# A change to a kernel

A Trainium2 kernel in raw Bass. Each change is traced through the code before it is run; then its result is given, and at the end why.

## The inputs

From the reference program:

~~~python
kernel_name = 'mk_flamingo_gated_d4_seqx_r8_c490f4'
~~~

The reference program's inputs, by name, type and shape:

~~~text
x: float32 [4, 256, 128]
ctx_1024: float32 [4, 256, 128]
g_xattn: float32 [4]
g_ffn: float32 [4]
L0_xattn_Wq: float32 [128, 128]
L0_xattn_bq: float32 [128]
L0_xattn_Wk: float32 [128, 128]
L0_xattn_bk: float32 [128]
L0_xattn_Wv: float32 [128, 128]
L0_xattn_bv: float32 [128]
L0_xattn_Wo: float32 [128, 128]
L0_xattn_bo: float32 [128]
L0_ffn_gate_w: float32 [8, 128]
L0_ffn_we_gate: float32 [8, 128, 128]
L0_ffn_we_up: float32 [8, 128, 128]
L0_ffn_we_down: float32 [8, 128, 128]
L0_ffn_ws_gate: float32 [256, 128]
L0_ffn_ws_up: float32 [256, 128]
L0_ffn_ws_down: float32 [128, 256]
L1_xattn_ptb_gamma: float32 [128]
L1_xattn_W_fused: float32 [128, 2176]
L1_xattn_W_attn_out: float32 [1024, 128]
L1_xattn_W_ff_out: float32 [512, 128]
L1_xattn_ca_gamma: float32 [128]
L1_xattn_ca_ctx_gamma: float32 [128]
L1_xattn_W_q: float32 [128, 1024]
L1_xattn_W_kv: float32 [128, 128]
L1_xattn_W_out: float32 [1024, 128]
L1_ffn_gate_w: float32 [16, 128]
L1_ffn_w1: float32 [16, 128, 512]
L1_ffn_w2: float32 [16, 512, 128]
L2_xattn_Wq: float32 [128, 128]
L2_xattn_bq: float32 [128]
L2_xattn_Wk: float32 [128, 128]
L2_xattn_bk: float32 [128]
L2_xattn_Wv: float32 [128, 128]
L2_xattn_bv: float32 [128]
L2_ffn_gate_w: float32 [8, 128]
L2_ffn_expert_bias: float32 [8]
L2_ffn_w_up: float32 [8, 176, 128]
L2_ffn_w_down: float32 [8, 128, 176]
L2_ffn_shared_w_up: float32 [176, 128]
L2_ffn_shared_w_down: float32 [128, 176]
L3_xattn_Wq: float32 [128, 128]
L3_xattn_bq: float32 [128]
L3_xattn_Wk: float32 [128, 128]
L3_xattn_bk: float32 [128]
L3_xattn_Wv: float32 [128, 128]
L3_xattn_bv: float32 [128]
L3_xattn_Wo: float32 [128, 128]
L3_xattn_bo: float32 [128]
L3_xattn_rel_key_table: float32 [257, 8]
L3_xattn_rel_value_table: float32 [257, 8]
L3_ffn_ln1_w: float32 [128]
L3_ffn_ln2_w: float32 [128]
L3_ffn_wqkv: float32 [192, 128]
L3_ffn_wo: float32 [128, 128]
L3_ffn_gate_w: float32 [8, 128]
L3_ffn_w13: float32 [8, 512, 128]
L3_ffn_w2: float32 [8, 128, 256]
~~~

## The kernel

This version passes the check below. Parts that the changes do not touch are left out, as marked.

~~~python
from contextlib import ExitStack
import numpy as np
import concourse.bass as bass
from concourse import mybir
F32 = mybir.dt.float32
BF16 = mybir.dt.bfloat16
U32 = mybir.dt.uint32
ALU = mybir.AluOpType
ACT = mybir.ActivationFunctionType
X = mybir.AxisListType.X
B, S, D = 4, 256, 128
N = B * S
P = 128
NT = N // P
HALF = 512
H = 16
HD = D // H
DH = 64
# ... lines 19 to 26 left out
UNITS = 8
NEG = -3.0e38
STAGES = 8
def half(i):
    return slice(HALF * i, HALF * (i + 1))
def tile(t):
    return slice(P * t, P * (t + 1))
class Counted:
    def __init__(self, sem, past):
        self.sem, self.past = sem, past
def until(eng, counted, n):
    eng.wait_ge(counted.sem, n + counted.past)
class Attention:
    def __init__(self, sems, totals, width, causal, iters, units, staged_by, projected_by):
        self.width, self.causal, self.iters, self.units = width, causal, iters, units
        self.per_group = 4 if width == HD else 1
        self.groups = units // self.per_group
        self.staged_by = staged_by
        def counted(what, per_iteration):
            c = Counted(sems[what], totals.get(what, 0))
            totals[what] = c.past + per_iteration * iters
            return c
        self.staged = counted("staged", staged_by)
# ... lines 50 to 52 left out
        self.exped = counted("exped", units)
        self.turned = [counted(f"turned{c}", self.count(c, units)) for c in range(2)]
# ... lines 55 to 63 stand in the diff
        return 1 if self.causal and self.qt(u) == 0 else 2
    def count(self, c, u):
        return sum(1 for v in range(u) if c < self.key_tiles(v))
    def ends_group(self, u):
        return u >= 0 and (u + 1) % self.per_group == 0
def wait_count(eng, sem, per, it, n):
    if isinstance(it, int):
        if per * it + n > 0:
            until(eng, sem, per * it + n)
    elif n > 0:
        until(eng, sem, it * per + n)
def build(nc, a, out):
    ctx = ExitStack()
    with ctx:
        def sb(name, shape, dt=F32):
            return ctx.enter_context(nc.sbuf_tensor(name, shape, dt))
        def sem(name):
            return ctx.enter_context(nc.semaphore(name))
        ps = ctx.enter_context(nc.psum_tensor("ps", [P, 8, HALF], F32))
# ... lines 83 to 85 left out
        h1T = sb("h1T", [P, N])
        sq = sb("sq", [P, N])
        xc = sb("xc", [P, N])
# ... lines 89 to 100 stand in the diff
        rope = sb("rope", [P, 4, S])
        gates = sb("gates", [P, 8])
        iota = sb("iota", [P, SLOTS])
# ... lines 104 to 113 stand in the diff
        WA1 = 8 * D
        w1 = sb("w1", [P, 8 * D + D + DH + 8 * D + 8 * D + D + DH + 8 * D])
        up2 = sb("up2", [P, E2, HID2], BF16)
        dn2 = sb("dn2", [P, E2, 2, D], BF16)
        arena = sb("arena", [P, 2 * E1 * FF1])
        q_all = sb("q_all", [P, N])
# ... lines 120 to 131 stand in the diff
        lg2 = sb("lg2", [P, NT, E1])
        small = sb("small", [P, 8, NT])
# ... lines 134 to 140 left out
        a_sb = prob[:, 1, :, :].rearrange("p j k -> p (j k)").rearrange("p (i n) -> p i n", i=2)
# ... lines 142 to 153 left out
        loads = {
# ... lines 155 to 166 left out
            "e1b": [(arena[:, E1 * FF1:], a["e1"][:, E1 * FF1:])],
            "w2": [(w2x[:, :, :], a["w2x"]), (w3x[:, :, :], a["w3x"])],
# ... lines 169 to 175 stand in the diff
        }
        C_BQ0, C_BQR0, C_BK0, C_BKR0, C_BO0, C_PTB, C_CA, C_CTX, C_BQ2, C_BK2, C_BQ3, C_BK3, C_BO3, C_LN1, C_LN2 = range(15)
        def col(i):
            return cols[:, i:i + 1]
# ... lines 180 to 234 left out
        def scores(pe, A, it, u):
            wait_count(pe, A.exped, A.units, it, max(0, u - 1))
            for jp in range(2):
                o = ps[:, sc_bank(u, 2 * jp), :].rearrange("p (j k) -> p j k", j=2)
                last = A.score(jp, it, u, o, A.key_tiles(u) * P)
            last.then_inc(A.scored.sem, 1)
        def turn(pe, A, it, u):
            until(pe, A.exped, it * A.units + u + 1)
            for c in range(A.key_tiles(u)):
                wait_count(pe, A.moved[c], A.count(c, A.units), it, A.count(c, u))
                for j in range(4):
                    last = nc.tensor.transpose(ps[:, 4 + c, tile(j)], prob[:, u % 2, j, tile(c)], ident[:, :])
                last.then_inc(A.turned[c].sem, 1)
        def weigh(pe, A, it, u):
# ... lines 249 to 288 stand in the diff
            else:
# ... lines 290 to 293 left out
        def attn_dve(v, A):
            def maxima(it, u):
                until(v, A.scored, it * A.units + u + 1)
                b0 = sc_bank(u, 0)
                s = ps[:, b0:b0 + 2, :].rearrange("p b (j k) -> p (b j) k", j=2)[:, :, 0:A.key_tiles(u) * P]
                nc.vector.tensor_reduce(negmax[:, u % 2, :], s, X, ALU.max, negate=True).then_inc(A.maxed.sem, 1)
            def move(it, u):
# ... lines 301 to 328 stand in the diff
            else:
# ... lines 330 to 333 left out
        def attn_act(act, A):
            def exps(it, u):
                until(act, A.maxed, it * A.units + u + 1)
# ... lines 337 to 345 stand in the diff
                    return
# ... lines 347 to 369 stand in the diff
            else:
# ... lines 371 to 373 left out
                    A.after_act(act, it)
# ... lines 375 to 386 stand in the diff
            A.probT = lambda it, u, c, j: probT[:, u % 2, c, tile(j)]
# ... lines 388 to 395 stand in the diff
                                        km[32 * g:32 * g + 32, 2 * jp:2 * jp + 2, 0:nk], start=True, stop=True)
                if causal:
                    last = nc.tensor.matmul(o[:, :, nk - P:nk], identb[:, :],
                                            causalb[:, :].unsqueeze(1).broadcast_to([P, 2, P]),
                                            start=False, stop=True, skip_group_check=True)
                return last
            def stage(v, it):
                cols_ = bass.ds(it * S, S)
                nc.vector.tensor_copy(q_st[:, 0, :], q_all[:, cols_]).then_inc(A.staged.sem, 1)
# ... lines 405 to 421 stand in the diff
                src = hT if w < 2 or qk_from_h else other
                for i in range(2):
                    if w == 0:
                        wait_h(pe, i)
                    nc.tensor.matmul(ps[:, 2 * w + i, :], wt[:, w, :], src[:, half(i)], start=True, stop=True).then_inc(done, 1)
# ... lines 427 to 440 left out
        def l0_attn_pe(pe):
            norm_pe(pe, 0, 0, xT, x_ready(0))
            pe.wait_ge(ld["w0"], 16)
            rope_pe(pe, w0, 0, ctxT, norm_ready(0), q0, False)
            pe.wait_ge(k0, 4)
            for t in range(NT):
# ... lines 447 to 467 stand in the diff
                y = tmp
            nc.vector.scalar_tensor_tensor(xT[:, half(i)], y, gates[:, gate:gate + 1], xT[:, half(i)],
                                           ALU.mult, ALU.add).then_inc(x_done, 1)
        def l0_attn_dve(v):
# ... lines 472 to 478 left out
            nc.vector.tensor_copy(causalb[:, :], causal[:, :]).then_inc(made, 1)
            norm_dve(v, 0, 0, xT, hT, None)
# ... lines 481 to 492 stand in the diff
            act.wait_ge(made, 1)
# ... lines 494 to 516 left out
        def choose(v, src, e, ks):
            for t in range(NT):
                ins = nc.vector.max(top8[:, t, :], src[:, t, 0:e])
# ... lines 520 to 604 left out
        def l0_ffn_dve(v):
# ... lines 606 to 620 left out
            for i in range(2):
                v.wait_ge(M0.downed, M0.counted + len(M0.units))
                residual(v, 1, i, ps[:, i, :], 1, None, None)
        WB = 8 * P + P + DH + 8 * P
# ... lines 625 to 631 stand in the diff
                for c in range(9):
                    src = q_src if c < 8 else k_src
# ... lines 634 to 639 stand in the diff
                                            DH ** -0.5, None, ALU.mult).then_inc(A.staged.sem, 1)
# ... lines 641 to 647 left out
            def score(jp, it, u, o, nk):
                for s in range(2):
                    r = slice(DH * jp, DH * jp + DH)
                    last = nc.tensor.matmul(o[:, s, 0:nk], q_st[r, 2 * (u % 4) + s, tile(A.qt(u))], km[r, 0, 0:nk],
                                            start=True, stop=True)
                    if causal:
                        last = nc.tensor.matmul(o[:, s, nk - P:nk], identb[:, :], causalb[:, :],
# ... lines 655 to 661 stand in the diff
        A1b = wide(False, WB, hT, cT)
        v1 = [[sem(f"L1{x}_v"), sem(f"L1{x}_v_done"), sem(f"L1{x}_o")] for x in "ab"]
        y1 = sem("L1_y")
        def wide_pe(pe, A, base, v_src, s):
            for t in range(NT):
# ... lines 667 to 675 stand in the diff
                    mm = nc.tensor.matmul(ps[:, i, :], w, big[:, c, half(i)], start=(c == 0), stop=(c == 7))
# ... lines 677 to 698 left out
        def l1_attn_dve(v):
# ... lines 700 to 703 left out
            v.wait_ge(M1.downed, M1.counted + len(M1.units))
            for i in range(2):
                nc.vector.tensor_tensor(h1T[:, half(i)], h1T[:, half(i)], ps[:, i, :], ALU.add).then_inc(y1, 1)
            values_dve(v, None, v1[0][0], v1[0][1], 1, DH)
            attn_dve(v, A1a)
            v.wait_ge(y1, 2)
            for i in range(2):
                v.wait_ge(v1[0][2], i + 1)
                nc.vector.tensor_tensor(h1T[:, half(i)], h1T[:, half(i)], ps[:, i, :], ALU.add).then_inc(y1, 1)
            norm_dve(v, 5, 5, h1T, hT, col(C_CA))
            values_dve(v, None, v1[1][0], v1[1][1], 1, DH)
            attn_dve(v, A1b)
            for i in range(2):
                v.wait_ge(v1[1][2], i + 1)
                residual(v, 2, i, ps[:, i, :], 2, None, None)
        r1 = [sem(f"R1_{x}") for x in ("logits", "shifted", "exped", "chosen", "ranked", "ready")]
        f1 = {x: sem(f"F1_{x}") for x in ("turned", "tokens", "spread", "spread_sb", "hot", "sent", "gathered",
# ... lines 721 to 836 left out
        a2 = {x: sem(f"A2_{x}") for x in ("proj", "q", "prod", "kext", "vals", "vtok", "vext", "scored", "maxed",
                                          "exped", "turned", "moved", "weighed", "mixed", "outturned")}
# ... lines 839 to 844 left out
        def l2_attn_pe(pe):
# ... lines 846 to 865 left out
            def scores(t):
                if t >= 2:
                    pe.wait_ge(a2["exped"], t - 1)
                nc.tensor.matmul(ps[:, t % 2, 0:S], q_all[:, tile(t)], k_all[:, S * (t // 2):S * (t // 2) + S],
                                 start=True, stop=True)
# ... lines 871 to 877 stand in the diff
                    scores(t + 1)
                pe.wait_ge(a2["exped"], t + 1)
                if t >= 2:
                    pe.wait_ge(a2["moved"], t - 1)
# ... lines 882 to 894 left out
        def l2_attn_act(act):
# ... lines 896 to 899 left out
            for t in range(NT):
# ... lines 901 to 903 left out
                nc.scalar.activation(prob2[:, t % 2, 0:S + 1], ps[:, t % 2, 0:S + 1], ACT.Exp, bias=negmax[:, t % 2, 0:1],
                                     accum_out=rsum[:, t % 2, 0:1]).then_inc(a2["exped"], 1)
        def l2_attn_dve(v):
# ... lines 907 to 915 left out
            for w, dst in enumerate((v_tok, v_ext)):
                for i in range(2):
                    v.wait_ge(a2["vals"], 2 * w + i + 1)
                    nc.vector.tensor_tensor(dst[:, 4 * i:4 * i + 4, :], ps[:, (6, 0)[w] + i, :].rearrange("p (t n) -> p t n", t=4),
                                            bv[:, 1:2, :].broadcast_to([P, 4, D]), ALU.add).then_inc(a2[("vtok", "vext")[w]], 1)
            v.wait_ge(a2["vtok"], 2)
            def mix(t):
# ... lines 923 to 929 stand in the diff
                nc.vector.tensor_scalar(o, o, rsum[:, t % 2, 1:2], None, ALU.mult).then_inc(a2["mixed"], 1)
            for t in range(NT):
                v.wait_ge(a2["scored"], t + 1)
                nc.vector.tensor_reduce(negmax[:, t % 2, 0:1], ps[:, t % 2, 0:S + 1], X, ALU.max, negate=True).then_inc(a2["maxed"], 1)
# ... lines 934 to 972 left out
            def spread(n):
                e, i = n // 2, n % 2
                if n >= 2:
                    pe.wait_ge(f2["scale"], n - 1)
                for t in range(4):
                    mm = nc.tensor.matmul(ps[:, 6 + n % 2, tile(t)], comb[:, 4 * i + t, e:e + 1].broadcast_to([P, P]),
                                          ident[:, :], start=True, stop=True)
                mm.then_inc(f2["up"], 1)
# ... lines 981 to 1038 left out
        def l2_ffn_dve(v):
# ... lines 1040 to 1058 left out
            for n in range(n2):
# ... lines 1060 to 1063 left out
                for c in range(2):
                    m = widths[c]
                    v.wait_ge(f2["relu"], 2 * n + c + 1)
                    nc.vector.tensor_tensor(hq[n % 2][c][0:m, :], hr[n % 2][c][0:m, :], hr[n % 2][c][0:m, :],
                                            ALU.mult).then_inc(f2["square"], 1)
            v.wait_ge(f2["summed"], n2)
# ... lines 1070 to 1076 stand in the diff
        relv = w1[:, 0:2 * S * HD].rearrange("p (c q d) -> p c q d", c=2, q=S)
# ... lines 1078 to 1084 stand in the diff
                                    km_all[32 * g:32 * g + 32, 2 * jp:2 * jp + 2, S * b:S * b + S],
                                    start=True, stop=True)
            for s in range(2):
                for c in range(2):
                    last = nc.tensor.matmul(o[:, s, tile(c)], rel[:, c, H * b + 4 * g + 2 * jp + s, :], ident[:, :],
                                            start=False, stop=True, skip_group_check=True)
# ... lines 1091 to 1098 stand in the diff
        A3x.output = lambda it, g: att[:, S * g + P * it:S * g + P * it + P]
        def rel_scores_pe(pe, it):
            pe.wait_ge(a3["spreadq"], 16 * 64 * (it + 1))
            for o in range(16):
                for c in range(2):
# ... lines 1104 to 1106 left out
                    for q8 in range(8):
                        q = 8 * o + q8
                        r = slice(32 * (q // 32), 32 * (q // 32) + HD)
                        m = P * c - (P * it + q) + S - 1
                        mm = nc.tensor.matmul(ps[:, n % 8, q8:HALF:8], relk[r, m:m + P], qd[r, :, q % 32],
# ... lines 1112 to 1117 stand in the diff
                eng.wait_ge(a3["rk"], n + 1)
                if n:
                    eng.wait_ge(a3["rk_sb"], n)
                copy(rel[:, c, :, 8 * o:8 * o + 8], ps[:, n % 8, :].rearrange("p (h q) -> p h q", q=8)).then_inc(a3["rk_sb"], 1)
        def rel_values_pe(pe, it):
# ... lines 1123 to 1132 left out
            mm.then_inc(a3["rt"], 1)
            pe.wait_ge(a3["rn"], it + 1)
# ... lines 1135 to 1140 stand in the diff
        def rel_values_dve(v, it):
            for i in range(2):
                v.wait_ge(a3["rv"], 2 * it + i + 1)
                nc.vector.tensor_copy(rv_sb[0:64, half(i)], ps[0:64, i, :]).then_inc(a3["rv_sb"], 1)
            v.wait_ge(a3["rt"], it + 1)
            until(v, A3x.inverted, 4 * (it + 1))
            for b in range(B):
                ins = nc.vector.tensor_tensor(
                    rn_sb[:, tile(b)].rearrange("p (h d) -> p h d", d=HD),
                    ps[:, 2, :].rearrange("p (d b h) -> p b h d", d=HD, b=B)[:, b, :, :],
# ... lines 1151 to 1161 stand in the diff
            norm_pe(pe, 9, 9, xT, x_ready(6))
            for w, src in enumerate((hT, ctxT)):
                for i in range(2):
                    if w == 0:
                        pe.wait_ge(n_out, 19 + i)
                    nc.tensor.matmul(ps[:, 2 * w + i, :], w3x[:, w, :], src[:, half(i)], start=True, stop=True).then_inc(a3["proj"], 1)
            pe.wait_ge(a3["q"], 2)
# ... lines 1169 to 1179 stand in the diff
                v.wait_ge(a3["proj"], 1 + i)
                nc.vector.tensor_scalar(q_all[:, half(i)], ps[:, i, :], col(C_BQ3), HD ** -0.5, ALU.add, ALU.mult).then_inc(a3["q"], 1)
            for i in range(2):
                v.wait_ge(a3["proj"], 3 + i)
                for j in range(4):
                    nc.vector.tensor_scalar(km_all[:, j, half(i)], ps[:, 2 + i, :], col(C_BK3), hmask[:, j:j + 1],
# ... lines 1186 to 1194 stand in the diff
        def l3_attn_sp(sp):
            for it in range(2):
                if it == 0:
                    sp.wait_ge(a3["q"], 2)
                else:
                    sp.wait_ge(a3["rk"], 32)
                for h in range(H):
                    for c in range(4):
                        src = q_all[HD * h:HD * h + HD, :].rearrange("p (b s) -> p b s", b=B)[:, :, P * it + 32 * c:P * it + 32 * c + 32]
# ... lines 1204 to 1211 stand in the diff
            norm_pe(pe, 10, 10, xT, x_ready(7))
            norm_pe(pe, 11, None, h1T, None)
            pe.wait_ge(ld["w3"], 16)
            rope_pe(pe, w3f[:, 0:4 * D].rearrange("p (w n) -> p w n", w=4), 0, None, norm_ready(11), s3["qk"], True)
            pe.wait_ge(s3["qk_done"], 4)
            for t in range(NT):
                mm = nc.tensor.matmul(ps[:, t // 4, (t % 4) * P:(t % 4) * P + 32], hT[:, tile(t)], w3f[:, 4 * D:4 * D + 32],
# ... lines 1219 to 1227 stand in the diff
                pe.wait_ge(ld["m3"], 16)
                pe.wait_ge(r3[3], 1)
# ... lines 1230 to 1237 left out
        def l3_ffn_dve(v):
            norm_dve(v, 10, 10, xT, h1T, None)
            norm_dve(v, 11, None, h1T, hT, col(C_LN1))
# ... lines 1241 to 1251 stand in the diff
            link(v, nc.vector.tensor_tensor(small[:, 3, :], top8[:, :, 0], top8[:, :, 1], ALU.add))
            link(v, nc.vector.reciprocal(small[:, 4, :], small[:, 3, :]))
# ... lines 1254 to 1309 left out
_TURN = [8 * (e // 8) + (e % 8 + 4) % 8 for e in range(D)]
# ... lines 1311 to 1331 left out
def kernel(**inputs):
# ... lines 1333 to 1336 left out
    zero = np.zeros(D, np.float32)
# ... lines 1338 to 1345 stand in the diff
        w["L2_xattn_bq"], w["L2_xattn_bk"], w["L3_xattn_bq"], w["L3_xattn_bk"], w["L3_xattn_bo"],
# ... lines 1347 to 1364 left out
    parts = [np.stack([ff[:, HALF + P * e:HALF + P * e + P], ff[:, P * e:P * e + P],
# ... lines 1366 to 1375 left out
    sd = np.zeros((2, P, D), np.float32)
# ... lines 1377 to 1389 stand in the diff
    c["m3"] = m3.transpose(4, 0, 1, 2, 3).reshape(P, -1)
# ... lines 1391 to 1400 left out
~~~

## The check

Each version is built for the chip and then run in the instruction-level simulator with its race detector on. The run must end, and the outputs must be finite and agree with the reference within bounds. A version can fail by a data race, a semaphore race, a deadlock, NaN or inf, wrong values, a read of memory that it has not written, or a refusal by the build. The simulator fills memory that was never written with NaN and refuses most reads of bytes that still belong to an earlier tile.

## Change 1, to the kernel above

~~~diff
--- before.py
+++ after.py
@@ -55,9 +55,13 @@
         self.moved = [counted(f"moved{c}", self.count(c, units)) for c in range(2)]
         self.weighed = counted("weighed", units)
         self.inverted = counted("inverted", self.groups)
+        self.widened = counted("widened", self.groups)
+        self.spread = counted("spread", self.groups)
+        self.spread_sb = counted("spread_sb", self.groups)
         self.normed = counted("normed", self.groups)
-        self.outturned = counted("outturned", self.groups)
-        self.stored = counted("stored", self.groups)
+        outs = self.groups if width == HD else 0
+        self.outed = counted("outed", outs)
+        self.stored = counted("stored", outs)
     def qt(self, u):
         return u // 4 % 2
     def key_tiles(self, u):
@@ -89,12 +93,10 @@
         ident = sb("ident", [P, P])
         identb = sb("identb", [P, P], BF16)
         meaner = sb("meaner", [P, P])
-        before = sb("before", [P, P])
         beforeb = sb("beforeb", [P, P], BF16)
-        ones = sb("ones", [P, P])
+        ones = sb("ones", [P, 1])
         onesb = sb("onesb", [P, P], BF16)
         zerob = sb("zerob", [P, HALF], BF16)
-        causal = sb("causal", [P, P])
         causalb = sb("causalb", [P, P], BF16)
         cols = sb("cols", [P, 32])
         hmask = sb("hmask", [P, 4])
@@ -104,10 +106,10 @@
         iota_e = sb("iota_e", [P, E1])
         slot_of = sb("slot_of", [P, E1])
         eps = sb("eps", [P, 1])
-        w0 = sb("w0", [P, 6, D])
+        w0 = sb("w0", [P, 9, D])
         bv = sb("bv", [P, 3, D])
         w2x = sb("w2x", [P, 3, D])
-        w3x = sb("w3x", [P, 4, D])
+        w3x = sb("w3x", [P, 8, D])
         gw = sb("gw", [P, E0 + E1 + E2 + E3])
         ebias = sb("ebias", [P, E2])
         mA = sb("mA", [P, 48 * D])
@@ -120,12 +122,16 @@
         k_all = sb("k_all", [P, N])
         q_st = sb("q_st", [P, 8, S])
         km = sb("km", [P, 4, S])
-        v_all = sb("v_all", [P, NT, H * (HD + 1)])
+        v_all = sb("v_all", [P, NT, D])
+        v_st = sb("v_st", [P, 2, D])
         prob = sb("prob", [P, 2, 4, S])
         probT = sb("probT", [P, 2, 2, HALF])
         negmax = sb("negmax", [P, 2, 4])
         rsum = sb("rsum", [P, 4, H])
-        onorm = sb("onorm", [P, 2, 4 * DH])
+        onorm = sb("onorm", [P, HALF])
+        before, causal = onorm[:, 0:P], onorm[:, P:2 * P]
+        sums = sb("sums", [P, 4, H])
+        rspread = sq[:, :].rearrange("p (g q) -> p g q", g=2)
         big = arena[:, E1 * FF1:].rearrange("p (c t) -> p c t", c=8)
         att = xc
         lg = sb("lg", [P, NT, E1])
@@ -169,7 +175,7 @@
             "f2": [(mA[:, 0:E2 * HID2], a["up2"].rearrange("p e n -> p (e n)")),
                    (mA[:, E2 * HID2:E2 * HID2 + E2 * 2 * D], a["dn2"].rearrange("p e c n -> p (e c n)"))],
             "m3": [(mA[:, :], a["m3"])],
-            "w3": [(w0[:, :, :].rearrange("p w n -> p (w n)")[:, 0:5 * D + 32], a["w3f"])],
+            "w3": [(w0[:, :, :].rearrange("p w n -> p (w n)")[:, 0:8 * D + 32], a["w3f"])],
             "r3": [(w1[:, 0:2 * S * HD], a["relv"].rearrange("p c q d -> p (c q d)")),
                    (iota[:, 512:512 + HID2 + 2 * D], a["sh2"])]
                   + [(iota[32 * c:32 * c + HD, 0:2 * S - 1], a["relk"]) for c in range(4)],
@@ -249,40 +255,58 @@
             for c in range(A.key_tiles(u)):
                 until(pe, A.moved[c], it * A.count(c, A.units) + A.count(c, u) + 1)
             g = u // A.per_group
-            if u % A.per_group == 0:
-                wait_count(pe, A.stored, A.groups, it, max(0, g - 1))
-            w = A.width + 1
-            for j in range(4):
-                off = (u % A.per_group * 4 + A.head(j)) * w
-                for c in range(A.key_tiles(u)):
-                    last = nc.tensor.matmul(ps[:, 6 + g % 2, off:off + w], A.probT(it, u, c, j), A.value(it, u, c, j),
-                                            start=(c == 0), stop=(c == A.key_tiles(u) - 1))
+            last_c = A.key_tiles(u) - 1
+            if A.width == HD:
+                if u % 4 == 0:
+                    wait_count(pe, A.normed, A.groups, it, g)
+                for j in range(4):
+                    for c in range(last_c + 1):
+                        last = nc.tensor.matmul(ps[32 * j:32 * j + HD, 6, tile(u % 4)], A.value(it, u, c, j),
+                                                A.probT(it, u, c, j), start=(c == 0), stop=(c == last_c),
+                                                skip_group_check=True)
+            else:
+                wait_count(pe, A.normed, A.groups, it, max(0, g - 1))
+                for p in range(2):
+                    for c in range(last_c + 1):
+                        last = nc.tensor.matmul(ps[DH * p:DH * p + DH, 6 + u % 2, 0:S], A.value(it, u, c, p),
+                                                probT[:, u % 2, c, S * p:S * p + S], start=(c == 0), stop=(c == last_c),
+                                                skip_group_check=True)
             last.then_inc(A.weighed.sem, 1)
-        def out_turn(pe, A, it, g):
+        def spread(pe, A, it, g):
+            until(pe, A.widened, it * A.groups + g + 1)
+            if A.width == HD:
+                wait_count(pe, A.stored, A.groups, it, g)
+                for i in range(4):
+                    last = nc.tensor.matmul(ps[:, 7, tile(i)], A.inverse(g)[:, tile(i)], ident[:, :], start=True, stop=True)
+            else:
+                for i in range(2):
+                    last = nc.tensor.matmul(ps[:, 6 + g % 2, S + P * i:S + P * i + P], A.inverse(g)[:, tile(i)], ident[:, :],
+                                            start=True, stop=True, skip_group_check=True)
+            last.then_inc(A.spread.sem, 1)
+        def out_project(pe, A, it, g):
             until(pe, A.normed, it * A.groups + g + 1)
-            nb = 1 if A.width == HD else 2
-            for i in range(nb):
-                last = nc.tensor.transpose(ps[:, 6 + g % 2, tile(i)], onorm[:, g % 2, tile(i)], ident[:, :])
-            last.then_inc(A.outturned.sem, 1)
+            for i in range(4):
+                last = nc.tensor.matmul(ps[:, 7, 0:P], A.wo(i), onorm[:, tile(i)], start=(i == 0), stop=(i == 3))
+            last.then_inc(A.outed.sem, 1)
         def attn_pe(pe, A):
             def iteration(it):
                 A.project(pe, it)
                 if A.staged_by:
                     until(pe, A.staged, it * A.staged_by + A.staged_by)
                 scores(pe, A, it, 0)
-                for u in range(A.units):
+                for u in range(A.units + 3):
                     if u + 1 < A.units:
                         scores(pe, A, it, u + 1)
-                    turn(pe, A, it, u)
-                    if u >= 1:
+                    if u < A.units:
+                        turn(pe, A, it, u)
+                    if 1 <= u <= A.units:
                         weigh(pe, A, it, u - 1)
-                    if A.ends_group(u - 2):
-                        out_turn(pe, A, it, (u - 2) // A.per_group)
-                weigh(pe, A, it, A.units - 1)
-                for u in (A.units - 2, A.units - 1):
-                    if A.ends_group(u):
-                        out_turn(pe, A, it, u // A.per_group)
-                until(pe, A.stored, it * A.groups + A.groups)
+                        if A.ends_group(u - 1):
+                            spread(pe, A, it, (u - 1) // A.per_group)
+                    if A.width == HD and u >= 3 and A.ends_group(u - 3):
+                        out_project(pe, A, it, (u - 3) // A.per_group)
+                done = A.stored if A.width == HD else A.normed
+                until(pe, done, it * A.groups + A.groups)
             if A.loop:
                 with pe.Fori(0, A.iters) as it:
                     iteration(it)
@@ -301,28 +325,32 @@
                 until(v, A.turned[0], it * A.count(0, A.units) + A.count(0, u) + 1)
                 wait_count(v, A.weighed, A.units, it, max(0, u - 1))
                 nc.vector.tensor_copy(A.moved_to(it, u, 0), A.moved_from(0)).then_inc(A.moved[0].sem, 1)
+            def invert(it, g):
+                until(v, A.exped, it * A.units + (g + 1) * A.per_group)
+                nh = 4 * A.per_group
+                nc.vector.reciprocal(rsum[:, g % 4, 0:nh], sums[:, g % 4, 0:nh]).then_inc(A.inverted.sem, 1)
             def normalise(it, g):
-                until(v, A.weighed, it * A.units + (g + 1) * A.per_group)
-                wait_count(v, A.outturned, A.groups, it, max(0, g - 1))
-                nh = 4 * A.per_group
-                o = ps[:, 6 + g % 2, 0:nh * (A.width + 1)].rearrange("p (h w) -> p h w", h=nh)
-                nc.vector.reciprocal(rsum[:, A.rslot(g), 0:nh], o[:, :, A.width]).then_inc(A.inverted.sem, 1)
-                until(v, A.inverted, it * A.groups + g + 1)
-                nc.vector.tensor_tensor(
-                    onorm[:, g % 2, 0:nh * A.width].rearrange("p (h w) -> p h w", h=nh), o[:, :, 0:A.width],
-                    rsum[:, A.rslot(g), 0:nh].unsqueeze(2).broadcast_to([P, nh, A.width]), ALU.mult).then_inc(A.normed.sem, 1)
+                until(v, A.spread_sb, it * A.groups + g + 1)
+                if A.width == HD:
+                    wait_count(v, A.outed, A.groups, it, g)
+                    until(v, A.weighed, it * A.units + (g + 1) * 4)
+                    ins = nc.vector.tensor_tensor(onorm[:, :], ps[:, 6, :], rspread[:, g % 2, :], ALU.mult)
+                else:
+                    until(v, A.weighed, it * A.units + g + 1)
+                    ins = nc.vector.tensor_tensor(A.output(it, g), ps[:, 6 + g % 2, 0:S].rearrange("p (c q) -> p c q", c=2),
+                                                  rspread[:, g % 2, 0:S].rearrange("p (c q) -> p c q", c=2), ALU.mult)
+                ins.then_inc(A.normed.sem, 1)
             def iteration(it):
                 A.stage(v, it)
-                for u in range(A.units):
-                    maxima(it, u)
-                    if u >= 1:
+                for u in range(A.units + 2):
+                    if u < A.units:
+                        maxima(it, u)
+                    if 1 <= u <= A.units:
                         move(it, u - 1)
+                        if A.ends_group(u - 1):
+                            invert(it, (u - 1) // A.per_group)
                     if A.ends_group(u - 2):
                         normalise(it, (u - 2) // A.per_group)
-                move(it, A.units - 1)
-                for u in (A.units - 2, A.units - 1):
-                    if A.ends_group(u):
-                        normalise(it, u // A.per_group)
             if A.loop:
                 with v.Fori(0, A.iters) as it:
                     iteration(it)
@@ -337,9 +365,12 @@
                 for c in range(2):
                     wait_count(act, A.turned[c], A.count(c, A.units), it, A.count(c, max(0, u - 1)))
                 n = A.key_tiles(u) * P
+                g, at = u // A.per_group, 4 * (u % A.per_group)
                 for j in range(4):
                     s = ps[:, sc_bank(u, j), :].rearrange("p (j k) -> p j k", j=2)[:, j % 2, 0:n]
-                    last = nc.scalar.activation(prob[:, u % 2, j, 0:n], s, ACT.Exp, bias=negmax[:, u % 2, j:j + 1])
+                    h = at + A.head(j)
+                    last = nc.scalar.activation(prob[:, u % 2, j, 0:n], s, ACT.Exp, bias=negmax[:, u % 2, j:j + 1],
+                                                accum_out=sums[:, g % 4, h:h + 1])
                 last.then_inc(A.exped.sem, 1)
             def move(it, u):
                 if A.key_tiles(u) < 2:
@@ -347,23 +378,33 @@
                 until(act, A.turned[1], it * A.count(1, A.units) + A.count(1, u) + 1)
                 wait_count(act, A.weighed, A.units, it, max(0, u - 1))
                 nc.scalar.copy(A.moved_to(it, u, 1), A.moved_from(1)).then_inc(A.moved[1].sem, 1)
+            def widen(it, g):
+                until(act, A.inverted, it * A.groups + g + 1)
+                wait_count(act, A.spread, A.groups, it, max(0, g - 1))
+                nh, w = (H, 32) if A.width == HD else (4, DH)
+                nc.scalar.copy(A.inverse(g).rearrange("p (h w) -> p h w", w=w),
+                               rsum[:, g % 4, 0:nh].unsqueeze(2).broadcast_to([P, nh, w])).then_inc(A.widened.sem, 1)
+            def spread_move(it, g):
+                until(act, A.spread, it * A.groups + g + 1)
+                wait_count(act, A.normed, A.groups, it, max(0, g - 1))
+                src, n = (ps[:, 7, :], HALF) if A.width == HD else (ps[:, 6 + g % 2, S:2 * S], S)
+                nc.scalar.copy(rspread[:, g % 2, 0:n], src).then_inc(A.spread_sb.sem, 1)
             def store(it, g):
-                until(act, A.outturned, it * A.groups + g + 1)
-                nb = 1 if A.width == HD else 2
-                nc.scalar.copy(A.output(it, g), ps[:, 6 + g % 2, 0:nb * P] if nb == 1 else
-                               ps[:, 6 + g % 2, 0:nb * P].rearrange("p (b t) -> p b t", b=nb)).then_inc(A.stored.sem, 1)
+                until(act, A.outed, it * A.groups + g + 1)
+                nc.scalar.copy(A.output(it, g), ps[:, 7, 0:P]).then_inc(A.stored.sem, 1)
             def iteration(it):
                 A.stage_act(act, it)
-                for u in range(A.units):
-                    exps(it, u)
-                    if u >= 1:
+                for u in range(A.units + 4):
+                    if u < A.units:
+                        exps(it, u)
+                    if 1 <= u <= A.units:
                         move(it, u - 1)
-                    if A.ends_group(u - 3):
-                        store(it, (u - 3) // A.per_group)
-                move(it, A.units - 1)
-                for u in (A.units - 3, A.units - 2, A.units - 1):
-                    if A.ends_group(u):
-                        store(it, u // A.per_group)
+                        if A.ends_group(u - 1):
+                            widen(it, (u - 1) // A.per_group)
+                    if A.ends_group(u - 2):
+                        spread_move(it, (u - 2) // A.per_group)
+                    if A.width == HD and A.ends_group(u - 4):
+                        store(it, (u - 4) // A.per_group)
             if A.loop:
                 with act.Fori(0, A.iters) as it:
                     iteration(it)
@@ -375,12 +416,13 @@
         def nothing(*_):
             pass
         attn_sems = {x: sem(f"attn_{x}") for x in ("staged", "projected", "scored", "maxed", "exped", "turned0", "turned1",
-                                                   "moved0", "moved1", "weighed", "inverted", "normed", "outturned", "stored")}
+                                                   "moved0", "moved1", "weighed", "inverted", "widened", "spread", "spread_sb",
+                                                   "normed", "outed", "stored")}
         attn_totals = {}
         def attention(width, causal, iters, units, staged_by, projected_by, loop):
             A = Attention(attn_sems, attn_totals, width, causal, iters, units, staged_by, projected_by)
             A.loop = loop
-            A.rslot = lambda g: g % 2
+            A.inverse = lambda g: km[:, 2 * (g % 2):2 * (g % 2) + 2, :].rearrange("p a s -> p (a s)")
             A.head = lambda j: j
             A.project = A.stage = A.stage_act = nothing
             A.before_pe = A.after_pe = A.before_dve = A.after_dve = A.before_act = A.after_act = nothing
@@ -388,8 +430,8 @@
             A.moved_to = lambda it, u, c: probT[:, u % 2, c, :]
             A.moved_from = lambda c: ps[:, 4 + c, :]
             return A
-        def narrow(causal, value):
-            A = attention(HD, causal, B, UNITS, 5, 0, True)
+        def narrow(causal, value, wo):
+            A = attention(HD, causal, B, UNITS, 6, 0, True)
             def score(jp, it, u, o, nk):
                 g = u % 4
                 last = nc.tensor.matmul(o[:, :, 0:nk], q_st[32 * g:32 * g + 32, 0, tile(A.qt(u))],
@@ -405,17 +447,21 @@
                 for j in range(4):
                     nc.vector.tensor_scalar(km[:, j, :], k_all[:, cols_], hmask[:, j:j + 1], None,
                                             ALU.mult).then_inc(A.staged.sem, 1)
-            A.score, A.stage, A.value = score, stage, value
+                nc.vector.tensor_copy(v_st[:, :, :], v_all[:, bass.ds(it * 2, 2), :]).then_inc(A.staged.sem, 1)
+            A.score, A.stage, A.value, A.wo = score, stage, value, wo
+            A.inverse = lambda g: q_st[:, 2 + 2 * (g % 2):4 + 2 * (g % 2), :].rearrange("p a s -> p (a s)")
             A.output = lambda it, g: att[:, bass.ds(it * S + g * P, P)]
             return A
         def value_narrow(it, u, c, j):
             h = 4 * (u % 4) + j
-            return v_all[:, bass.ds(it * 2 + c, 1), h * (HD + 1):(h + 1) * (HD + 1)]
+            return v_st[:, c, h * HD:(h + 1) * HD]
         def value_grouped(it, u, c, j):
             h = u % 4
-            return v_all[:, bass.ds(it * 2 + c, 1), h * (HD + 1):(h + 1) * (HD + 1)]
-        A0 = narrow(False, value_narrow)
-        q0, k0, v0, o0 = sem("L0_qk"), sem("L0_qk_done"), sem("L0_v"), sem("L0_o")
+            return v_st[:, c, h * HD:(h + 1) * HD]
+        A0 = narrow(False, value_narrow, lambda i: w0[:, 5 + i, :])
+        def clear_bank(v):
+            nc.vector.memset(ps[:, 6, :], 0.0)
+        q0, k0, v0 = sem("L0_qk"), sem("L0_qk_done"), sem("L0_v")
         v0d, t0 = sem("L0_v_done"), sem("L0_t")
         def rope_pe(pe, wt, first, other, wait_h, done, qk_from_h):
             for w in range(4):
@@ -447,21 +493,16 @@
                 mm = nc.tensor.matmul(ps[:, t // 4, tile(t % 4)], ctxT[:, tile(t)], w0[:, 4, :], start=True, stop=True)
             mm.then_inc(v0, 1)
             attn_pe(pe, A0)
-            for i in range(2):
-                until(pe, A0.stored, 8)
-                nc.tensor.matmul(ps[:, i, :], w0[:, 5, :], att[:, half(i)], start=True, stop=True).then_inc(o0, 1)
         def values_dve(v, layer, done, vd, heads, width):
-            nc.vector.memset(v_all[:, :, 0:heads * (width + 1)], 1.0).then_inc(vd, 1)
-            v.wait_ge(vd, 1)
             v.wait_ge(done, 1)
-            for t in range(NT):
-                o = v_all[:, t, 0:heads * (width + 1)].rearrange("p (h w) -> p h w", h=heads)[:, :, 0:width]
-                s = ps[:, t // 4, (t % 4) * P:(t % 4) * P + heads * width].rearrange("p (h w) -> p h w", h=heads)
+            n = heads * width
+            for i in range(2):
+                o = v_all[:, 4 * i:4 * i + 4, 0:n]
+                src = ps[:, i, :].rearrange("p (t n) -> p t n", t=4)[:, :, 0:n]
                 if layer is None:
-                    nc.vector.tensor_copy(o, s).then_inc(vd, 1)
+                    nc.vector.tensor_copy(o, src).then_inc(vd, 1)
                 else:
-                    nc.vector.tensor_tensor(o, s, bv[:, layer, 0:heads * width].rearrange("p (h w) -> p h w", h=heads),
-                                            ALU.add).then_inc(vd, 1)
+                    nc.vector.tensor_tensor(o, src, bv[:, layer:layer + 1, 0:n].broadcast_to([P, 4, n]), ALU.add).then_inc(vd, 1)
         def residual(v, k, i, y, gate, bias, tmp):
             if bias is not None:
                 link(v, nc.vector.tensor_scalar(tmp, y, bias, None, ALU.add))
@@ -481,12 +522,13 @@
             rope_dve(v, q0, k0, [col(C_BQ0), col(C_BQR0), col(C_BK0), col(C_BKR0)], t0)
             v.wait_ge(k0, 4)
             values_dve(v, 0, v0, v0d, H, HD)
-            v.wait_ge(v0d, 1 + NT)
+            v.wait_ge(v0d, 2)
+            clear_bank(v)
             attn_dve(v, A0)
             v.wait_ge(gated, 1)
             for i in range(2):
-                v.wait_ge(o0, i + 1)
-                residual(v, 0, i, ps[:, i, :], 0, col(C_BO0), a_sb[:, i, :])
+                until(v, A0.stored, 2 * B)
+                residual(v, 0, i, att[:, half(i)], 0, col(C_BO0), a_sb[:, i, :])
         def l0_attn_act(act):
             act.wait_ge(ld["c"], 16 * len(loads["c"]))
             nc.scalar.activation(gates[:, :], gates[:, :], ACT.Tanh).then_inc(gated, 1)
@@ -625,7 +667,7 @@
         M1 = Mlp(20, 30 * D, 4, 1, False)
         cT = k_all
         def wide(causal, base, q_src, k_src):
-            A = attention(DH, causal, B, UNITS, 5, 9, True)
+            A = attention(DH, causal, B, UNITS, 6, 9, True)
             A.head = lambda j: j // 2 + 2 * (j % 2)
             def project(pe, it):
                 cols_ = bass.ds(it * S, S)
@@ -634,6 +676,7 @@
                     nc.tensor.matmul(ps[:, c // 2, (c % 2) * S:(c % 2 + 1) * S], w1[:, base + P * c:base + P * c + P],
                                      src[:, cols_], start=True, stop=True).then_inc(A.projected.sem, 1)
             def stage(v, it):
+                nc.vector.tensor_copy(v_st[:, :, 0:DH], v_all[:, bass.ds(it * 2, 2), 0:DH]).then_inc(A.staged.sem, 1)
                 for c in range(0, 4, 2):
                     until(v, A.projected, it * 9 + c + 2)
                     nc.vector.tensor_scalar(q_st[:, c:c + 2, :].rearrange("p c s -> p (c s)"), ps[:, c // 2, :],
@@ -655,7 +698,8 @@
                                                 start=False, stop=True, skip_group_check=True)
                 return last
             A.project, A.stage, A.stage_act, A.score = project, stage, stage_act, score
-            A.value = lambda it, u, c, j: v_all[:, bass.ds(it * 2 + c, 1), 0:DH + 1]
+            A.value = lambda it, u, c, p: v_st[:, c, 0:DH]
+            A.inverse = lambda g: km[:, 1 + g % 2, :]
             A.output = lambda it, u: big[:, 2 * (u % 4):2 * (u % 4) + 2, bass.ds(it * S + A.qt(u) * P, P)]
             return A
         A1a = wide(True, 0, hT, hT)
@@ -667,9 +711,9 @@
                 mm = nc.tensor.matmul(ps[:, t // 4, (t % 4) * P:(t % 4) * P + DH], v_src[:, tile(t)],
                                       w1[:, base + 9 * P:base + 9 * P + DH], start=True, stop=True)
             mm.then_inc(s[0], 1)
-            pe.wait_ge(s[1], 1 + NT)
+            pe.wait_ge(s[1], 2)
             attn_pe(pe, A)
-            until(pe, A.stored, A.groups * B)
+            until(pe, A.normed, A.groups * B)
             for i in range(2):
                 for c in range(8):
                     w = w1[:, base + 9 * P + DH + P * c:base + 9 * P + DH + P * c + P]
@@ -871,7 +915,7 @@
                 nc.tensor.matmul(ps[:, t % 2, S:S + 1], prod[:, tile(t)], ones[:, 0:1], start=True, stop=True).then_inc(a2["scored"], 1)
             def out_turn(t):
                 pe.wait_ge(a2["mixed"], t + 1)
-                nc.tensor.transpose(ps[:, 6 + t // 4, tile(t % 4)], onorm[:, t % 2, 0:P], ident[:, :]).then_inc(a2["outturned"], 1)
+                nc.tensor.transpose(ps[:, 6 + t // 4, tile(t % 4)], onorm[:, tile(t % 2)], ident[:, :]).then_inc(a2["outturned"], 1)
             scores(0)
             for t in range(NT):
                 if t + 1 < NT:
@@ -923,7 +967,7 @@
                 v.wait_ge(a2["weighed"], t + 1)
                 if t >= 2:
                     v.wait_ge(a2["outturned"], t - 1)
-                o = onorm[:, t % 2, 0:P]
+                o = onorm[:, tile(t % 2)]
                 link(v, nc.vector.reciprocal(rsum[:, t % 2, 1:2], rsum[:, t % 2, 0:1]))
                 link(v, nc.vector.scalar_tensor_tensor(o, v_tok[:, t, :], prob2[:, t % 2, S:S + 1], ps[:, 4 + t % 2, 0:D],
                                                        ALU.mult, ALU.add))
@@ -1070,7 +1114,7 @@
             for i in range(2):
                 residual(v, 5, i, ps[:, i, :], 5, None, None)
         a3 = {x: sem(f"A3_{x}") for x in ("proj", "q", "v", "v_done", "km", "spreadq", "rk", "rk_sb", "rv", "rv_sb",
-                                          "rt", "rn", "ro", "att", "o")}
+                                          "rt", "rn", "ro", "rf", "att", "o", "cleared")}
         rel = arena[:, :].rearrange("p (c h q) -> p c h q", c=2, h=B * H)
         qd = q_st[:, :, :].rearrange("p c s -> p (c s)").rearrange("p (h q) -> p h q", q=32)
         relk = iota[:, 0:2 * S - 1]
@@ -1078,7 +1122,6 @@
         km_all = mA[:, 0:4 * N].rearrange("p (j n) -> p j n", j=4)
         rv1 = w1[:, 4096:4480]
         A3x = attention(HD, False, 2, 16, 0, 0, False)
-        A3x.rslot = lambda g: g
         def score3(jp, it, u, o, nk):
             b, g = u // 4, u % 4
             last = nc.tensor.matmul(o, q_all[32 * g:32 * g + 32, S * b + P * it:S * b + P * it + P],
@@ -1091,8 +1134,8 @@
             return last
         def value3(it, u, c, j):
             h = 4 * (u % 4) + j
-            return v_all[:, 2 * (u // 4) + c, h * (HD + 1):(h + 1) * (HD + 1)]
-        A3x.score, A3x.value = score3, value3
+            return v_all[:, 2 * (u // 4) + c, h * HD:(h + 1) * HD]
+        A3x.score, A3x.value, A3x.wo = score3, value3, lambda i: w3x[:, 4 + i, :]
         A3x.probT = lambda it, u, c, j: rel[:, c, 4 * u + j, :]
         A3x.moved_to = lambda it, u, c: rel[:, c, 4 * u:4 * u + 4, :]
         A3x.moved_from = lambda c: ps[:, 4 + c, :].rearrange("p (j q) -> p j q", j=4)
@@ -1112,6 +1155,7 @@
                                               start=True, stop=True)
                     mm.then_inc(a3["rk"], 1)
             pe.wait_ge(a3["rk_sb"], 32 * (it + 1))
+            pe.wait_ge(a3["cleared"], it + 1)
         def rel_scores_move(eng, copy, it, c):
             for o in range(16):
                 n = 32 * it + 2 * o + c
@@ -1135,6 +1179,8 @@
             for b in range(B):
                 mm = nc.tensor.transpose(ps[:, 3, tile(b)], rn_sb[:, tile(b)], ident[:, :])
             mm.then_inc(a3["ro"], 1)
+            pe.wait_ge(a3["rf"], it + 1)
+            nc.tensor.matmul(ps[:, 4, :], w3x[:, 3, :], rn_sb[:, :], start=True, stop=True).then_inc(a3["o"], 1)
             pe.wait_ge(a3["att"], it + 1)
         rv_sb = h1T
         rn_sb = sq[:, 0:HALF]
@@ -1151,11 +1197,17 @@
                     rsum[:, b, :].unsqueeze(2).broadcast_to([P, H, HD]), ALU.mult)
             ins.then_inc(a3["rn"], 1)
             v.wait_ge(a3["ro"], it + 1)
+            nc.vector.tensor_copy(rn_sb[:, :], ps[:, 3, :]).then_inc(a3["rf"], 1)
+            v.wait_ge(a3["o"], it + 1)
             until(v, A3x.stored, 4 * (it + 1))
             o = att[:, :].rearrange("p (b s) -> p b s", b=B)[:, :, tile(it)]
-            nc.vector.tensor_tensor(o, o, ps[:, 3, :].rearrange("p (b s) -> p b s", b=B), ALU.add).then_inc(a3["att"], 1)
+            nc.vector.tensor_tensor(o, o, ps[:, 4, :].rearrange("p (b s) -> p b s", b=B), ALU.add).then_inc(a3["att"], 1)
         A3x.before_pe, A3x.after_pe = rel_scores_pe, rel_values_pe
-        A3x.before_dve = lambda v, it: rel_scores_move(v, nc.vector.tensor_copy, it, 0)
+        def before_dve3(v, it):
+            rel_scores_move(v, nc.vector.tensor_copy, it, 0)
+            v.wait_ge(a3["rk_sb"], 32 * (it + 1))
+            nc.vector.memset(ps[:, 6, :], 0.0).then_inc(a3["cleared"], 1)
+        A3x.before_dve = before_dve3
         A3x.before_act = lambda act, it: rel_scores_move(act, nc.scalar.copy, it, 1)
         A3x.after_dve = rel_values_dve
         def l3_attn_pe(pe):
@@ -1169,11 +1221,9 @@
             for t in range(NT):
                 mm = nc.tensor.matmul(ps[:, t // 4, tile(t % 4)], ctxT[:, tile(t)], w3x[:, 2, :], start=True, stop=True)
             mm.then_inc(a3["v"], 1)
-            pe.wait_ge(a3["v_done"], 1 + NT)
+            pe.wait_ge(a3["v_done"], 2)
             pe.wait_ge(a3["km"], 8)
             attn_pe(pe, A3x)
-            for i in range(2):
-                nc.tensor.matmul(ps[:, i, :], w3x[:, 3, :], att[:, half(i)], start=True, stop=True).then_inc(a3["o"], 1)
         def l3_attn_dve(v):
             norm_dve(v, 9, 9, xT, hT, None)
             for i in range(2):
@@ -1186,9 +1236,9 @@
                                             ALU.add, ALU.mult).then_inc(a3["km"], 1)
             values_dve(v, 2, a3["v"], a3["v_done"], H, HD)
             attn_dve(v, A3x)
-            for i in range(2):
-                v.wait_ge(a3["o"], i + 1)
-                residual(v, 6, i, ps[:, i, :], 6, col(C_BO3), a_sb[:, i, :])
+            v.wait_ge(a3["att"], 2)
+            for i in range(2):
+                residual(v, 6, i, att[:, half(i)], 6, col(C_BO3), a_sb[:, i, :])
         def l3_attn_act(act):
             norm_act(act, 9, 9, xT, None)
             attn_act(act, A3x)
@@ -1204,8 +1254,8 @@
                         dst = qd[32 * c:32 * c + HD, h:B * H:H, :]
                         sp.dma_start(dst, src).then_inc(a3["spreadq"], 16)
         w3f = w0[:, :, :].rearrange("p w n -> p (w n)")
-        A3f = narrow(True, value_grouped)
-        s3 = {x: sem(f"F3_{x}") for x in ("qk", "qk_done", "t", "v", "v_done", "o", "x2")}
+        A3f = narrow(True, value_grouped, lambda i: w3f[:, 4 * D + 32 + i * D:5 * D + 32 + i * D])
+        s3 = {x: sem(f"F3_{x}") for x in ("qk", "qk_done", "t", "v", "v_done", "x2")}
         r3 = [sem(f"R3_{x}") for x in ("logits", "shifted", "exped", "ready")]
         M3 = Mlp(28, 0, E3, 2, True)
         def l3_ffn_pe(pe):
@@ -1219,9 +1269,6 @@
                                       start=True, stop=True)
             mm.then_inc(s3["v"], 1)
             attn_pe(pe, A3f)
-            for i in range(2):
-                until(pe, A3f.stored, 8)
-                nc.tensor.matmul(ps[:, i, :], w3f[:, 4 * D + 32:5 * D + 32], att[:, half(i)], start=True, stop=True).then_inc(s3["o"], 1)
             norm_pe(pe, 12, None, h1T, None)
             logits_pe(pe, 12, E0 + E1 + E2, E3, r3[0])
             def first(pe):
@@ -1241,11 +1288,12 @@
             rope_dve(v, s3["qk"], s3["qk_done"], [0.0, 0.0, 0.0, 0.0], s3["t"])
             v.wait_ge(s3["qk_done"], 4)
             values_dve(v, None, s3["v"], s3["v_done"], 4, HD)
-            v.wait_ge(s3["v_done"], 1 + NT)
+            v.wait_ge(s3["v_done"], 2)
+            clear_bank(v)
             attn_dve(v, A3f)
             for i in range(2):
-                v.wait_ge(s3["o"], i + 1)
-                nc.vector.tensor_tensor(h1T[:, half(i)], h1T[:, half(i)], ps[:, i, :], ALU.add).then_inc(s3["x2"], 1)
+                until(v, A3f.stored, 2 * B)
+                nc.vector.tensor_tensor(h1T[:, half(i)], h1T[:, half(i)], att[:, half(i)], ALU.add).then_inc(s3["x2"], 1)
             norm_dve(v, 12, None, h1T, hT, col(C_LN2))
             softmax_dve(v, E3, r3[0], r3[1], r3[2])
             choose(v, lg, E3, 2)
@@ -1338,8 +1386,13 @@
     c["xT"] = w["x"].reshape(N, D).T
     c["ctxT"] = w["ctx_1024"].reshape(N, D).T
     c["gates"] = np.stack([w["g_xattn"], w["g_ffn"]], 1).reshape(1, 8)
+    def quadrants(wo):
+        parts = np.zeros((4, 4, 32, D), np.float32)
+        parts[:, :, :HD] = wo.reshape(4, 4, HD, D)
+        return list(parts.reshape(4, P, D))
     p = w["L0_xattn_Wq"], w["L0_xattn_Wk"]
-    c["w0"] = np.stack([p[0].T, p[0][_TURN].T, p[1].T, p[1][_TURN].T, w["L0_xattn_Wv"].T, w["L0_xattn_Wo"].T], 1)
+    c["w0"] = np.stack([p[0].T, p[0][_TURN].T, p[1].T, p[1][_TURN].T, w["L0_xattn_Wv"].T]
+                       + quadrants(w["L0_xattn_Wo"].T), 1)
     c["cols"] = np.stack([
         w["L0_xattn_bq"], w["L0_xattn_bq"][_TURN], w["L0_xattn_bk"], w["L0_xattn_bk"][_TURN], w["L0_xattn_bo"],
         w["L1_xattn_ptb_gamma"], w["L1_xattn_ca_gamma"], w["L1_xattn_ca_ctx_gamma"],
@@ -1377,13 +1430,14 @@
     sd[0] = w["L2_ffn_shared_w_down"].T[:P]
     sd[1, :HID2B] = w["L2_ffn_shared_w_down"].T[P:]
     c["sh2"] = np.concatenate([w["L2_ffn_shared_w_up"].T, sd[0], sd[1]], 1)
-    c["w3x"] = np.stack([w["L3_xattn_Wq"], w["L3_xattn_Wk"], w["L3_xattn_Wv"], w["L3_xattn_Wo"]], 1)
+    c["w3x"] = np.stack([w["L3_xattn_Wq"], w["L3_xattn_Wk"], w["L3_xattn_Wv"], w["L3_xattn_Wo"]]
+                        + quadrants(w["L3_xattn_Wo"]), 1)
     c["relk"] = w["L3_xattn_rel_key_table"][_REL_ROWS].T
     c["relv"] = w["L3_xattn_rel_value_table"][_REL_IDS].transpose(1, 0, 2, 3)
     f = w["L3_ffn_wqkv"]
     q, k, v = f[:D], f[D:D + 32], f[D + 32:]
     kx = k.reshape(4, 1, HD, D).repeat(4, 1).reshape(D, D)
-    c["w3f"] = np.concatenate([q.T, q[_TURN].T, kx.T, kx[_TURN].T, v.T, w["L3_ffn_wo"].T], 1)
+    c["w3f"] = np.concatenate([q.T, q[_TURN].T, kx.T, kx[_TURN].T, v.T] + quadrants(w["L3_ffn_wo"].T), 1)
     w13, w2 = w["L3_ffn_w13"], w["L3_ffn_w2"]
     m3 = np.stack([np.stack([w13[:, P * j:P * j + P], w13[:, 256 + P * j:256 + P * j + P], w2[:, :, P * j:P * j + P]], 1)
                    for j in range(2)], 1)
~~~

### Trace

1. The hunks, in order.
- Semaphores: `widened`, `spread`, `spread_sb`, `outed` are added, `outturned` leaves `Attention`.
- Buffers: `before` and `causal` become views of `onorm`, now `[P, HALF]`. `ones` shrinks, `w0` and `w3x` grow, `v_all` loses its ones column. New: `v_st`, `sums`, and `rspread` over `sq`.
- PE: `weigh` writes transposed output to bank 6 (6 or 7 when wide). New `spread` and `out_project` use bank 7 (`spread` 6 or 7 when wide).
- DVE: new `invert`, new `normalise`.
- ACT: `accum_out` into `sums`; `widen`, `spread_move`, new `store`.
- `narrow` and `wide`: `staged_by` 6, a `v_st` copy, `A.inverse` in `q_st` or `km`; `clear_bank`.
- L0, L3, L3 ffn: the final Wo matmuls go, residuals read `att`. L2: `onorm` reindexed.
- L3 attention: `rf`, `cleared`, a matmul into bank 4. Host: `quadrants`.

2. Counts. `values_dve` now increments `vd` twice and every printed wait is 2. `narrow.stage` increments 1+4+1 = 6. `wide` goes from 5 to 6 with one added copy. For A0, groups = 2 and iters = 4, so `until(v, A0.stored, 2 * B)` asks for 8, the full count. These agree.

3. Deadlock, narrow, g=0, it=0. DVE at u=4: `maxima(4)`, `move(3)`, `invert(0)` needs `exped` 4. ACT at u=4: `exps(4)`, `move(3)`, `widen(0)` needs `inverted` 1. PE at u=4: `scores(5)`, `turn(4)`, `weigh(3)`, `spread(0)` needs `widened` 1. ACT at u=5: `exps(5)`; `move(4)` needs `turned[1]` for unit 4 and `weighed` 3, both issued earlier; `spread_move(0)`. PE at u=5: `weigh(4)` waits `normed` 1, which DVE gives at u=5 after `maxima(5)`, `move(4)` and `spread_sb` 1. None needs a later PE step. `out_project(0)` is at u=6. `spread(1)` at u=8 waits `stored` 1, given by ACT at u=7 before `widen(1)` at u=8. The tail runs `spread_move(1)` at 9, `out_project(1)` at 10, `store(1)` at 11, all within the ranges. No cycle. In the wide case `weigh(u)` waits `normed` u-1, which DVE gives at its step u after `spread_move(u-2)` at ACT step u; all of these depend on earlier PE steps.

4. Bank 7, narrow. `spread` writes it, ACT reads it in `spread_move`, and `out_project` writes after `normed` g+1, which follows `spread_sb`. `store` waits `outed`; the next `spread` waits `stored` g. Ordered. Bank 6: `normalise(g)` waits `weighed` (g+1)*4 and the next group's `weigh` waits `normed`. Ordered.

5. Matmul output partitions. `ps[32 * j:32 * j + HD, 6, ...]` starts at 0, 32, 64, 96. The Trainium skill, "TensorE: Matmul & The Clock Gate", allows column tile positions at these four starts. Each (j, u) group runs c=0,1 back to back, so no later `start` splits an open group. Rows 8 to 31 of each quadrant are never written by the matmul; they rely on the memset and meet zero rows of `quadrants`.

6. Banks in the wide case. Could ACT reading `ps[:, 6 + g % 2, S:2 * S]` meet PE or DVE in that bank? `spread(g)` follows `weigh(g)` on PE. `normalise` waits `spread_sb`. `weigh(g+2)` waits `normed` g+1. Closed by those waits.

7. `sums` and `rsum`. Wide: `exps(u+4)` overwrites slot u%4 after ACT's `widen(u)`, which waited `inverted` u+1. `invert(g+4)` rewrites `rsum` after `exped` g+5, and DVE has passed `normalise(g)`, which chains back through `spread` to `widened`. Closed. `A.head` gives 0,2,1,3, matching partition half p with q chunk c. The accumulator is not seeded in the printed lines; L2's `accum_out` has the same form, and the Trainium skill does not say whether each ACTIVATE resets it, so this is left open.

8. `clear_bank` in L0: `nc.vector.memset(ps[:, 6, :], 0.0)` has no `then_inc`. What precedes it? `rope_pe` writes banks `2 * w + i`, so w=3 writes 6 and 7; DVE passes `v.wait_ge(k0, 4)` and `v0d` 2 first. The body of `rope_dve` is left out. What follows it? The next DVE instruction is the copy into `q_st[:, 0, :]` in `stage`, which increments `staged`. PE waits `staged` 6, then later `weigh(0)` writes `ps[0:8, 6, tile(0)]`, bytes that the memset also writes. No semaphore sits on the memset itself, and no DVE wait names its completion. The order rests on six later DVE instructions completing after it. The Trainium skill, "PSUM — Partial Sum Buffer", calls the VectorE queue strict FIFO and says engine-attached updates fire on completion. The printed kernel relies on the same pattern: in `rel_values_dve` only the last of four writes carries `ins.then_inc(a3["rn"], 1)`, and `exps` increments on `last` only. For a cross-engine consumer, the later increment covers the memset. The first DVE read, `normalise(0)`, comes after waits on `weighed` 4, reached through `staged`. Covered by the same chain.

9. `before_dve3`. The memset waits `rk_sb` 32*(it+1), so all copies out of bank `n % 8`, ACT's included, are complete. PE waits `cleared`. DVE's later read chains through `weighed`. Closed.

10. `rn_sb = sq[:, 0:HALF]` is `rspread[:, 0, :]`. DVE writes `rn_sb` in `rel_values_dve` after `normalise(2)` read slot 0. DVE waits before that write: `rv`, `rt`, `inverted`. PE increments `rv` in `after_pe`, after `until(pe, done, ...)` on `stored` 4, which follows all `normed`. Ordered. In it=1, ACT's `spread_move(0)` writes slot 0 after `spread`, which PE issues after `a3["att"]` 1, itself after `o`. The added `tensor_copy(rn_sb, ps[:, 3, :])` waits `ro`, the completion of the transposes reading `rn_sb`. The bank 4 write follows all moves through `stored`. `rsum[:, b, :]` matches slot `g % 4`.

11. `A3x.inverse` is `km`. Score3 uses `km_all` and `qd` uses `q_st`, so no clash. `widen(g)` waits `spread` g-1, the reader of that slot. Narrow `inverse` uses `q_st` chunks 2 to 5, apart from chunk 0. Wide uses `km[:, 1 + g % 2, :]`, 256 wide = 4*64, apart from `km[r, 0]`.

12. Next-iteration staging. In the narrow case DVE's `stage(it+1)` overwrites `v_st`, `km`, `q_st` after `normalise(last)` waited `weighed` for all units. Narrow `normalise(0)` of it+1 waits `outed` 2(it+1) through `wait_count`: for a loop register with n=0 it emits no wait. The chain still holds: `spread_sb` follows `spread`, issued by PE after `until(pe, done, ...)` on `stored`. Closed.

13. `before` and `causal` alias `onorm`. `causalb` is copied from `causal` with `made`; the lines building and copying `before` are left out. First `onorm` write is `normalise(0)`, far down the chain. Any later fp32 use of `before`, or of `ones` beyond one column, is not printed.

14. Space: `w0` +1536 B, `w3x` +2048, `v_st` +1024, `sums` +256; `before`, `causal`, `ones`, `v_all` free 512+512+508+512. Net about +2.8 KiB; the total cannot be formed. `w3f` needs 8*128+32 = 1056 of 1152 columns.

15. Weighing. No printed line gives a certain fault. The riskiest new access is the unsignalled memset in `clear_bank`, closed by PE's `until(pe, A.staged, ...)` on later DVE instructions; a race report there is the main alternative. The forecast is a pass.

Verdict before the run: it passes the check (chance of passing: 57 in 100).

### Result

The version failed with a data race.

~~~text
RaceCondition: Single-core race (core 0)
READ(v_all) without proper synchronization with prior op WRITE(v_all) which is DVE instruction #247, but this READ is only synchronized with DVE instructions through #246.
Prior Instruction I-5345 : DVE TensorCopy wait:S[L1a_v]>=1 out=[dt.float32@v_all_set:[[1024, 128], [128, 4], [1, 64]]] in=[dt.float32@ps_set:[[4096, 128], [128, 4], [1, 64]]]  update:S[L1a_v_done]++1
Current Instruction I-5352 : DVE TensorCopy out=[dt.float32@v_st_set:[[256, 128], [128, 2], [1, 64]]] in=[dt.float32@v_all_set:R[DVE_tmp_5359][[1024, 128], [128, 2], [1, 64]]]  update:S[attn_staged]++1
~~~

## Trying a fix

The message pairs a read and a write on one engine. DVE #247 is the second copy of `values_dve` into `v_all` (`L1a_v_done`++); the `v_st` copy in the `stage` of `wide` reads `v_all`, synchronized only through #246. Earlier PE alone read `v_all`, after `pe.wait_ge(s[1], 2)`. Change 1 adds `nc.vector.tensor_copy(v_st[:, :, 0:DH], v_all[:, bass.ds(it * 2, 2), 0:DH])` as the first work of `attn_dve(v, A1a)`, with no wait on DVE for that write. Queue order does not make the written data visible to the next instruction. A repair can have DVE wait for both increments before the loop, as L0 (`v0d`) and the L3 ffn (`v_done`) already do. `A1b` has the same gap on `v1[1][1]`. The `A3x` path reads `v_all` on PE after its wait, so it needs nothing.

~~~diff
--- before.py
+++ after.py
@@ -750,4 +750,5 @@
                 nc.vector.tensor_tensor(h1T[:, half(i)], h1T[:, half(i)], ps[:, i, :], ALU.add).then_inc(y1, 1)
             values_dve(v, None, v1[0][0], v1[0][1], 1, DH)
+            v.wait_ge(v1[0][1], 2)
             attn_dve(v, A1a)
             v.wait_ge(y1, 2)
@@ -757,4 +758,5 @@
             norm_dve(v, 5, 5, h1T, hT, col(C_CA))
             values_dve(v, None, v1[1][0], v1[1][1], 1, DH)
+            v.wait_ge(v1[1][1], 2)
             attn_dve(v, A1b)
             for i in range(2):
~~~

Each `values_dve` call makes exactly two increments, so a wait for 2 covers both halves of `v_all` before the loop copies them. The increments come from earlier DVE instructions, so no cycle arises, and no storage is added. The remaining risk is a second fault that this race hid: the wide loop, the L3 attention and their reuse of `sq`, `onorm` and `km` have not run. A pass is somewhat more likely than not. Chance of passing: 66 in 100.

The patched version deadlocked.

~~~text
DeadlockException: Deadlock detected!
simulate(): machine quiescent with 41 timeline(s) still parked — deadlock:
  core 0 I-5377: parked on SemWait { wait: SyncWait { sync_type: semaphore, id: 126, ant_name: Some("attn_scored"), wait_mode: sem_ge_reg, wait_value: None, wait_reg: Some("DVE_tmp_5374") }, receive_overhead_ns: 7 }
  core 0 I-5379: parked on DeviceAcquire { device: Engine { engine: DVE, component: WAIT_STAGE }, role: OTHER, parts: DeviceParts { mask: 65535, mode: 0 } }
  core 0 I-7404: parked on SemWait { wait: SyncWait { sync_type: semaphore, id: 136, ant_name: Some("attn_spread"), wait_mode: sem_ge_reg, wait_value: None, wait_reg: Some("Activation_tmp_7401") }, receive_overhead_ns: 4 }
  core 0 I-80: parked on SemWait { wait: SyncWait { sync_type: semaphore, id: 120, ant_name: Some("x_done"), wait_mode: sem_ge_imm, wait_value: Some(6), wait_reg: None }, receive_overhead_ns: 0 }
[cut]
~~~

### A second try, on top of the first

The first fault is gone, and a deadlock that it hid now shows. ACT waits on `attn_spread` and DVE on `attn_scored`, which fits `maxima(it, 0)`; the message is cut, so PE's wait is not shown. Change 1 runs ACT over `range(A.units + 4)` and guards `spread_move` only by `A.ends_group(u - 2)`. With `per_group` 1 that test is true for 8 and 9, at `u` = 10 and 11. So `spread_move(it, 8)` asks for 9 spreads of an iteration where PE gives 8. The ninth belongs to the next iteration, which likely needs ACT's `stage_act` first. In groups of four, 8, 9, 16 and 17 end no group. `ends_group` lacks an upper bound; bounding it by `self.units` cures every caller and keeps the loop length that narrow `store` needs.

~~~diff
--- before.py
+++ after.py
@@ -70,5 +70,5 @@
         return sum(1 for v in range(u) if c < self.key_tiles(v))
     def ends_group(self, u):
-        return u >= 0 and (u + 1) % self.per_group == 0
+        return 0 <= u < self.units and (u + 1) % self.per_group == 0
 def wait_count(eng, sem, per, it, n):
     if isinstance(it, int):
~~~

With the bound, wide ACT issues exactly eight `spread_move` calls per iteration, the last at `u` = 9, matching eight `spread` calls and the total of `spread_sb`. The other callers stay within range already, so their output is unchanged, and no wait or storage is added. The risk is a third fault in parts not yet reached: reuse of `sq` and `big` around the wide loops, or the new bank 4 matmul in L3. A pass is a little more likely than not. Chance of passing: 66 in 100.

The patched version passed the check.

The run confirms the wide waits and the bound in `ends_group` together (not run on a chip). They cure both faults; no printed overlap is lost beyond the wait that the read needs. The wait before `A1b` was not tested alone. Three points need correcting: the message shows `wait:S[L1a_v]>=1` on #247, the wait that stands before the loop of `values_dve`, so #247 is the first copy and not the second; before the change PE waited for `1 + NT`, not `2`; and "likely needs ACT's `stage_act`" guesses at left-out lines, while the printed `spread` needs a `widen` from ACT anyway.

## Why change 1 failed

The rule for the first fault comes from the message, and the Trainium skill, "VectorE: DVE Perf Modes", agrees: two consecutive DVE ops need a semaphore for a read after write, and stale tail columns were measured on trn2 without one. Before the change only PE read `v_all`, after `pe.wait_ge(s[1], 1 + NT)`; the wait that the change kept holds PE, not the new reader.

The rule for the second: every wait in an iteration must count only increments that can be given without a later step of the waiting engine. In A1a at `it` 0, A0's 8 included, the extra call waits for `spread` 17, while PE gives 16. The next one needs a `widen` from the blocked ACT.

On a chip DVE does not wait for completion either, but harm is unclear and not run: at `it` 0 the copy reads tiles 0 and 1, written by the first copy, and that page says one intervening DVE op removed the staleness.

The trace in hindsight. No step visited the writer and the new reader of `v_all` in L1. Step 2 came closest: "`values_dve` now increments `vd` twice and every printed wait is 2." It checked the value of the waits, not which engine waits. Step 12 looked at `v_st` only as a destination.

The printed code showed the gap. L0 and the L3 ffn have `v.wait_ge(v0d, 2)` and `v.wait_ge(s3["v_done"], 2)` before `attn_dve`, whereas the only printed L1 wait on this count, `pe.wait_ge(s[1], 2)`, is on PE.

Step 15's "No printed line gives a certain fault" was therefore false. The memset it ranked riskiest was not reported, although L0 runs first. Step 3 followed the loop tail only for the narrow case. Its "No cycle" did not hold for the wide case, where `A.ends_group(u - 2)` is also true at `u` = 10 and 11. The counts in steps 2 and 14 recount correctly.

To carry over. When a change moves the read of a buffer to another engine, check at every call site that the new reading engine itself waits on the writer's semaphore, or on one that is raised only after the write has completed, or, if it is also the writing engine, has an explicit drain between. This holds when writer and reader are both on VectorE, where program order does not make a read after write safe. When a loop is lengthened, check its tail for each group size, counting the calls on every engine.
